# A change to a kernel

A Trainium2 kernel in raw Bass. Each change is traced through the code before it is run; then its result is given, and at the end why.

## The inputs

From the reference program:

~~~python
kernel_name = 'mk_cond_resid_d2_seqx_r4_99b236'
~~~

The reference program's inputs, by name, type and shape:

~~~text
x: float32 [32, 64, 1024]
itok_B_2_6: int32 [32]
condB_codebook: float32 [32]
L0_cond_W_gate: float32 [2752, 1024]
L0_cond_W_up: float32 [2752, 1024]
L0_cond_W_down: float32 [1024, 2752]
L0_cond_A_gate: float32 [1, 16, 16, 1024]
L0_cond_B_gate: float32 [1, 16, 2752, 16]
L0_cond_A_up: float32 [1, 16, 16, 1024]
L0_cond_B_up: float32 [1, 16, 2752, 16]
L0_cond_A_down: float32 [1, 16, 16, 2752]
L0_cond_B_down: float32 [1, 16, 1024, 16]
L1_cond_weight: float32 [1024, 1024]
L1_cond_scale_log: float32 [1024, 8, 1]
L1_cond_lora_A: float32 [64, 1024]
L1_cond_lora_B: float32 [1024, 64]
~~~

## The kernel

This version passes the check below. Parts that the changes do not touch are left out, as marked.

~~~python
import concourse.bass as bass
from concourse import mybir
from contextlib import ExitStack
F32 = mybir.dt.float32
F32R = mybir.dt.float32r
I32 = mybir.dt.int32
U8 = mybir.dt.uint8
ALU = mybir.AluOpType
ACT = mybir.ActivationFunctionType
AX = mybir.AxisListType
P = 128
BATCH, SEQ, H = 32, 64, 1024
F = 2752
RANK, NADAPT = 16, 16
LRANK = 64
NCODE = 32
TG = 512
NG = BATCH * SEQ // TG
BG = TG // SEQ
NPAIR = BG // 2
NB = 3
KT = H // P
NT = F // P
FREST = F - NT * P
FT = NT + 1
FC = 3
HT = H // P
HALF_TG = TG // 2
WARM = 11
EARLY = 6
UNIT = KT * P
# ... lines 32 to 37 stand in the diff
SLOTS = 4
LN_B = FT + HT
PIECES = [(256 * i, 256) for i in range(5)] + [(1280, 384), (1664, 384)]
QCOLS = sum(w for _, w in PIECES)
QW = max(w for _, w in PIECES)
NQ = len(PIECES) * NG
assert QCOLS * NG == KT * H and U_FFN % SLOTS == 0
NPIECE = len(PIECES)
BUFFERS = 2
MID = NCODE // 2
QSTEPS = 5 + 2 * (NCODE - 1) + 4
EXP_STEPS = 27
SETUP_STEPS = 4 + 10 + 2 * 5 + 1
HALF = float(0.5)
LOG2E = 1.4426950408889634
LN2_HI, LN2_LO = 0.693359375, -2.12194440e-4
EXP_POLY = [1.9875691500e-4, 1.3981999507e-3, 8.3334519073e-3, 4.1665795894e-2, 1.6666665459e-1,
            5.0000001201e-1]
ROUND = 12582912.0
def build(nc, x_in, idx_in, code_in, w_in, agu_in, bgu_in, ad_in, bd_in, qw_in, slog_in, qa_in, qb_in,
          mask_gu_in, out):
    ctx = ExitStack()
    with ctx:
        def sb(name, shape, dt=F32):
            return ctx.enter_context(nc.sbuf_tensor(name, shape, dt))
        def sem(name):
            return ctx.enter_context(nc.semaphore(name))
        def dram(name, shape):
            return nc.dram_tensor(name, shape, F32, kind="Internal").ap()
        agu_g = dram("agu_gathered", [NG, 2, P, 2, 4, KT * RANK])
        bgu_g = dram("bgu_gathered", [NG, FT, NPAIR, 2 * RANK, 2 * P])
# ... lines 69 to 77 left out
        w_hi = sb("w_hi", [P, SLOTS, UNIT], F32R)
        w_lo = sb("w_lo", [P, SLOTS, UNIT], F32R)
        w_raw = sb("w_raw", [P, 2, UNIT])
# ... lines 81 to 105 left out
        idx_f = x1[0:1, 0, TG - 2 * BATCH:TG].rearrange("p (a n) -> p a n", a=2)
        idx = sb("idx", [1, BATCH], I32)
        def f32(ap):
            return ap.bitcast(F32)
        w_first = gated[:, :, :].rearrange("p a n -> p (a n)")
        b_second = x_raw.rearrange("p a (b n) -> p (a b) n", n=2 * P)[:, 0:NB, :]
        HALVES = (slice(0, UNIT // 2), slice(UNIT // 2, UNIT))
        FIRST_PARTS = (slice(0, 1), slice(1, 2), slice(2, 4), slice(4, 6), slice(6, KT))
        e_all = x1[:, :, :].rearrange("p a n -> p (a n)").rearrange("p (b n) -> p b n", n=KT * H // P)
        e_scale, e_recip, sn, sr, sp_, s1, s2 = (e_all[:, i, :] for i in range(7))
        sx = e_scale
        def bank(name):
            return ctx.enter_context(nc.psum_tensor(name, [P, TG], F32))
        gate_ps = [bank("gate_ps0"), bank("gate_ps1")]
        up_ps = [bank("up_ps0"), bank("up_ps1")]
        t_wide = ctx.enter_context(nc.psum_tensor("t_wide", [P, 2 * TG], F32))
        t_ps = t_wide[:, 0:TG]
        out_ps = [t_wide[:, TG:2 * TG], bank("out_ps1")]
        td_ps = [t_ps, gate_ps[0]]
        code_ps = bank("code_ps")[:, 0:NCODE]
        idx_loaded, code_loaded, masks_loaded = sem("idx_loaded"), sem("code_loaded"), sem("masks_loaded")
        slog_loaded, scale_stored = sem("slog_loaded"), sem("scale_stored")
        a_gathered, b_gathered, d_gathered = sem("a_gathered"), sem("b_gathered"), sem("d_gathered")
        w_loaded = [sem("w_loaded0"), sem("w_loaded1")]
        x_loaded = [sem("x_loaded0"), sem("x_loaded1")]
        b_first_loaded = sem("b_first_loaded")
        w_first_loaded, a_first_rounded = sem("w_first_loaded"), sem("a_first_rounded")
        half_rounded, half_split = sem("half_rounded"), sem("half_split")
        zero_made, table_loaded, t_zeroed = sem("zero_made"), sem("table_loaded"), sem("t_zeroed")
        b_early_gathered, b_rest_gathered = sem("b_early_gathered"), sem("b_rest_gathered")
# ... lines 136 to 141 stand in the diff
        q_ab_rounded, q_ab_split = sem("q_ab_rounded"), sem("q_ab_split")
        x_first_loaded = [sem(f"x_first_loaded{i}") for i in range(len(FIRST_PARTS))]
        x1_loaded = sem("x1_loaded")
        exp_step = sem("exp_step")
        w_rounded, w_split = sem("w_rounded"), sem("w_split")
        x_rounded, x_split = sem("x_rounded"), sem("x_split")
        b_rounded, b_split = sem("b_rounded"), sem("b_split")
        silu_done, act_rounded = sem("silu_done"), sem("act_rounded")
        prod_done, act_split, evac_done = sem("prod_done"), sem("act_split"), sem("evac_done")
        t_masked_s, t_rounded_s, t_rest_s = sem("t_masked_s"), sem("t_rounded_s"), sem("t_rest_s")
        t_summed, t_lower = sem("t_summed"), sem("t_lower")
        t_hi_placed, t_lo_placed = sem("t_hi_placed"), sem("t_lo_placed")
        xsum_done = sem("xsum_done")
        x1_stored, x1_free = sem("x1_stored"), sem("x1_free")
        out_stored = [sem("out_stored0"), sem("out_stored1")]
        out_rest_stored = sem("out_rest_stored")
        unit_done, x_used, delta_done = sem("unit_done"), sem("x_used"), sem("delta_done")
        lora_done = sem("lora_done")
        q_step, weff_stored, piece_stored = sem("q_step"), sem("weff_stored"), sem("piece_stored")
        setup_step, idx_ready, scale_ready = sem("setup_step"), sem("idx_ready"), sem("scale_ready")
        def by_tile(w, slot):
            return w[:, slot, :].rearrange("p (k c) -> p k c", k=KT)
        def is_ad(at):
            return U_AD <= at < U_D
        NARROW = P // 2
        R0, R1, R2, R3 = (slice(32 * j, 32 * j + 32) for j in range(4))
        LEFT, RIGHT = slice(0, P), slice(P, 2 * P)
        B_LO_ROWS, B_LO_OF = slice(P // 2, P), slice(0, NB, 2)
        def lo_hi_place(t, pair):
            return t[R2 if pair % 2 == 0 else R3, 2 * (pair // 2), LEFT if pair % 2 == 0 else RIGHT]
# ... lines 172 to 175 left out
        def a_parts(c):
            for h, w in enumerate((w_hi, w_lo)):
                tiles = by_tile(w, c % SLOTS)
                hi, lo = tiles[:, :, 0:NARROW], tiles[:, :, NARROW:P]
                if is_ad(c):
                    raw = w_raw[:, c % 2, :].rearrange("p (h b k c) -> p h k b c", h=2, k=KT, c=RANK)[:, h, :, :, :]
                    yield hi.rearrange("p k (b c) -> p k b c", c=RANK), lo.rearrange("p k (b c) -> p k b c", c=RANK), raw
                else:
                    raw = w_raw[:, c % 2, :].rearrange("p (m h e k c) -> p h m k e c", m=2, h=2, k=KT, c=RANK)
                    for m in range(2):
                        rows = slice(2 * RANK * m, 2 * RANK * m + 2 * RANK)
                        yield (hi[:, :, rows].rearrange("p k (e c) -> p k e c", c=RANK),
                               lo[:, :, rows].rearrange("p k (e c) -> p k e c", c=RANK), raw[:, h, m, :, :, :])
        t_rest, t_lower_rows = gated[0:NARROW, 0, :], gated[0:NARROW, 1, :]
        def by_pair(t, s):
            return t[:, s * HALF_TG:(s + 1) * HALF_TG].rearrange("r (s n) -> r s n", s=2)
        def by_token(t, s, m):
            return t[0:NARROW, s * HALF_TG:(s + 1) * HALF_TG].rearrange("r (s m n) -> r s m n", s=2, n=SEQ)[:, :, m, :]
        def wide(row, s):
            return t_wide[row:row + NARROW, s * TG:(s + 1) * TG].rearrange("r (s w n) -> r s w n", s=2, w=2)
        def raw_by_tile(c, last):
            return w_raw[:, c % 2, :].rearrange("p (k c) -> p k c", k=KT)
        def loop(engine, end):
            return nc.Fori(0, end, engines=[engine.engine], hint_back_edge=True)
        block = ctx.enter_context(nc.Block())
        @block.sync
        def _(sp):
            def wait(semaphore, value):
                sp.wait_ge(semaphore, value)
                sp.nop(nofuse=True)
            def load_unit(c, half, src):
# ... lines 207 to 212 stand in the diff
                return ad_g[bass.ds(g, 1), s, :, :, :].rearrange("a p b n -> (a p) (b n)")
            def w_eff(o):
                return weff_d[:, :, o * P:(o + 1) * P]
            def load_x(m, j, src):
                wait(x_split, m - 1)
                sp.dma_start(x_raw[:, j % 2, :], src[:, j, :]).then_inc(x_loaded[j % 2], 16)
            def by_row(src, pairs):
                return src[:, :, pairs, :, :].rearrange("a t c r n -> r (a t c) n")
            def load_b(n, src, width):
                wait(b_split, n + 1)
                sp.dma_start(b_raw[R2, :, 0:width], by_row(src, slice(0, 3))).then_inc(b_loaded, 16)
                sp.dma_start(b_raw[R3, :, 0:width], by_row(src, slice(1, 4))).then_inc(b_loaded, 16)
                sp.dma_start(b_raw[R0, B_LO_OF, 0:width], by_row(src, slice(0, 4, 3))).then_inc(b_loaded, 16)
                sp.dma_start(b_raw[R1, B_LO_OF, 0:width], by_row(src, slice(0, 4, 3))).then_inc(b_loaded, 16)
                sp.dma_start(b_raw[0:64, 1, 0:width],
                             src[:, :, 1:3, :, :].rearrange("a t c r n -> (a t c r) n")).then_inc(b_loaded, 16)
            def adapter(g, b):
                return bass.ds(sp.value_load(idx[0:1, bass.ds(g * BG + b, 1)], min_val=0, max_val=NADAPT - 1), 1)
            def gather_a(g, s, b, one):
                sp.dma_start(agu_g[bass.ds(g, 1), bass.ds(s, 1), :, :, b, :].rearrange("a s p m n -> (a s p) m n"),
                             agu_in[one, :, :, :].rearrange("a p m n -> (a p) m n")).then_inc(a_gathered, 16)
            def gather_b(g, s, b, one, part=slice(0, FT), gathered=b_gathered):
                rows, pair = slice(b % 2 * RANK, b % 2 * RANK + RANK), bass.ds(s * 2 + b // 2, 1)
                sp.dma_start(bgu_g[bass.ds(g, 1), part, pair, rows, :].rearrange("a t c k n -> (a t) (c k) n"),
                             bgu_in[one, part, :, :].rearrange("a t k n -> (a t) k n")).then_inc(gathered, 16)
            def gather_d(g, s, b, one):
                rows, pair = slice(b % 2 * RANK, b % 2 * RANK + RANK), bass.ds(s * 2 + b // 2, 1)
                sp.dma_start(ad_g[bass.ds(g, 1), :, :, bass.ds(s * 4 + b, 1), :].rearrange("a t p b n -> (a t) p (b n)"),
                             ad_in[one, :, :, :].rearrange("a t p n -> (a t) p n")).then_inc(d_gathered, 16)
                sp.dma_start(bd_g[bass.ds(g, 1), :, pair, rows, :].rearrange("a t c k n -> (a t) (c k) n"),
                             bd_in[one, :, :, :].rearrange("a t k n -> (a t) k n")).then_inc(d_gathered, 16)
            sp.dma_start(idx_raw[:, :], idx_in).then_inc(idx_loaded, 16)
            for part, loaded in zip(FIRST_PARTS, x_first_loaded):
# ... lines 246 to 248 left out
                sp.dma_start(x_staged[:, part, :], x_in[0, :, part, :]).then_inc(loaded, 16)
            first += [adapter(0, b) for b in range(BG // 2, BG)]
            def load_a_first(s):
                c = U_A + s
                raw = w_raw[:, c % 2, :].rearrange("p (m b n) -> p m b n", m=2, b=BG // 2)
                wait(w_split, c - 1)
                for b in range(BG // 2):
                    sp.dma_start(raw[:, :, b, :],
                                 agu_in[first[s * (BG // 2) + b], :, :, :].rearrange("a p m n -> (a p) m n")).then_inc(w_loaded[c % 2], 16)
            load_a_first(0)
            load_a_first(1)
            def load_b_rows(raw, n, part, loaded):
                for b in part:
                    at = (R3 if b // 2 == 3 else R2).start + b % 2 * RANK
                    sp.dma_start(raw[at:at + RANK, min(b // 2, 2), :],
                                 bgu_in[first[b], n, :, :].rearrange("a r n -> (a r) n")).then_inc(loaded, 16)
            def copy_b(raw, copied):
                sp.dma_start(raw[R3, 0:2, :], raw[R2, 1:3, :]).then_inc(copied, 16)
                sp.dma_start(raw[R0, 0:2, :], raw[R2, 0:2, :]).then_inc(copied, 16)
                sp.dma_start(raw[R1, 0:2, :], raw[R2, 0:3:2, :]).then_inc(copied, 16)
            load_b_rows(b_raw, 0, range(BG), b_first_loaded)
            wait(x_split, 2)
            load_b_rows(b_second, 1, range(BG // 2), b_second_loaded)
            load_unit(5, 0, w_in[5 - U_P, :, :])
            wait(b_first_loaded, 16 * BG)
            copy_b(b_raw, b_loaded)
            load_b_rows(b_second, 1, range(BG // 2, BG), b_second_loaded)
            load_unit(6, 0, w_in[6 - U_P, :, :])
            wait(b_second_loaded, 16 * BG)
            copy_b(b_second, b_second_copied)
            for b in range(BG):
                if b == 1:
# ... lines 281 to 288 stand in the diff
                gather_b(0, b // 4, b % 4, first[b], slice(3, EARLY), b_early_gathered)
            def b_source(g, n):
                if n < FT:
                    return bgu_g[bass.ds(g, 1), n:n + 1, :, :, :]
                return bd_g[bass.ds(g, 1), n - FT:n - FT + 1, :, :, :]
            def ffn(g, last, first_group=False):
                half = g * (U_FFN // 2)
                def before(c):
                    if 41 <= c <= 5 + 2 * NT and c % 2 == 1:
                        q = (c - 5) // 2
                        load_b(g * LN_B + q, b_source(g, q), 2 * P)
                    if 52 <= c <= 73 and (c - 52) % 3 == 0:
                        n = FT + (c - 52) // 3
                        load_b(g * LN_B + n, b_source(g, n), P)
                    if 50 <= c <= 71 and (c - 50) % 3 == 0:
                        j = (c - 50) // 3
                        if last:
                            if j == 0:
                                wait(x1_stored, 16 * HT)
                            load_x((g + 1) * KT + j, j, x1_d[0, :, :, :])
                        else:
                            load_x((g + 1) * KT + j, j, x_in[bass.ds(g + 1, 1), :, :, :].rearrange("a p k n -> (a p) k n"))
                def unit(c):
# ... lines 312 to 317 stand in the diff
                        load_unit(c, half, w_in[c - U_P - FC, :, :])
                    elif last:
                        load_unit(c, half, w_eff(c - U_FFN))
                    elif c < U_FFN + U_A:
                        load_unit(c, half, w_in[c - U_FFN, :, :])
                    elif c < U_FFN + SLOTS:
                        load_unit(c, half, a_gu(g + 1, c - U_FFN - U_A))
                    else:
                        load_unit(c, half, w_in[c - U_FFN - U_P, :, :])
# ... lines 327 to 335 stand in the diff
                                wait(b_early_gathered, 16 * BG)
                            if first_group and i == 0 and k == 2 * (EARLY - 2):
                                wait(b_rest_gathered, 16 * BG)
                            load_b(g * LN_B + q,
                                   bgu_g[bass.ds(g, 1), bass.ds(q, 1), :, :, :], 2 * P)
                        if k % 4 == 1:
                            gather_d(g, i, k // 4, adapter(g, i * 4 + k // 4))
                        if k % 4 == 3 and not last:
                            one = adapter(g + 1, i * 4 + k // 4)
                            gather_a(g + 1, i, k // 4, one)
                            gather_b(g + 1, i, k // 4, one)
                        if first_group and i == 0 and k < BG:
                            gather_b(0, k // 4, k % 4, first[k], slice(EARLY, FT), b_rest_gathered)
                if first_group:
                    for i in range(2):
                        pairs(i)
                else:
                    with loop(sp, 2) as i:
                        pairs(i)
                wait(d_gathered, (g + 1) * (2 * 16 * BG))
                for c in range(40, U_FFN):
                    unit(c)
                if not last:
                    wait(a_gathered, (g + 1) * (16 * BG))
                for c in range(U_FFN, U_FFN + SLOTS):
                    if last:
                        wait_w_eff(c - U_FFN)
                    unit(c)
                if not last:
                    wait(b_gathered, (g + 1) * (16 * BG))
                    load_b((g + 1) * LN_B, b_source(g + 1, 0), 2 * P)
                    unit(U_FFN + 4)
                    unit(U_FFN + 5)
                    unit(U_FFN + 6)
                    load_b((g + 1) * LN_B + 1, b_source(g + 1, 1), 2 * P)
                    unit(U_FFN + 7)
# ... lines 372 to 374 left out
            def second(g, last):
                half = NG * (U_FFN // 2) + g * (HT // 2)
                def store(o, cols=slice(0, TG), extra=0, stored=None):
                    wait(evac_done, (NG + g) * HT + (o + 1 + BUFFERS + extra))
                    sp.dma_start(out[bass.ds(g, 1), o, :, cols].rearrange("a p n -> (a p) n"),
                                 x1[:, o % 2, cols]).then_inc(stored or out_stored[o % 2], 16)
                def load(c):
                    if c < HT:
                        wait_w_eff(c)
                    load_unit(c, half, w_eff(c % HT))
                load(SLOTS)
                load(SLOTS + 1)
# ... lines 387 to 390 left out
                for o in range(HT):
# ... lines 392 to 396 left out
                    c = SLOTS + 2 + o
                    if c < (HT if last else HT + SLOTS):
                        load(c)
                    if o < KT // 2 and not last:
                        part = slice(2 * o, 2 * o + 2)
                        sp.dma_start(x_staged[:, part, :],
                                     x1_d[bass.ds(g + 1, 1), :, part, :].rearrange("a p k n -> (a p) k n")).then_inc(x1_loaded, 16)
            ffn(0, False, True)
            with loop(sp, NG - 2) as g:
                ffn(g + 1, False)
            ffn(NG - 1, True)
            for credited in out_stored:
                sp.sem_inc(credited, 16)
            with loop(sp, NG - 1) as g:
# ... lines 411 to 416 left out
        def _(pool):
            def wait(semaphore, value):
                pool.wait_ge(semaphore, value)
                pool.nop(nofuse=True)
            def load_adapter(g, i, raw=q_b):
                at, width = PIECES[i]
                for rows in (slice(0, LRANK), slice(LRANK, 2 * LRANK)):
                    pool.dma_start(q_a[rows, :], qa_in[:, bass.ds(g * 8 + at // 256, 1), :].rearrange("r a n -> r (a n)")).then_inc(q_ab_loaded, 16)
# ... lines 425 to 482 left out
            def row(g, i, r):
                at, width = PIECES[i]
                return scale_row[r:r + 1, bass.ds(g * QCOLS + at, width)].to_broadcast([P, width])
            def load_piece(g, i):
                at, width = PIECES[i]
                pool.dma_start(q_w[:, 0:width], qw_in[:, bass.ds(g * QCOLS + at, width)]).then_inc(q_loaded, 16)
# ... lines 489 to 499 left out
                    after = (g, i + 1) if i + 1 < NPIECE else (g + 1, 0)
                    wait(delta_done, n + 1)
                    load_adapter(*after)
                    wait(q_step, n * QSTEPS + (3 + QSTEPS))
                    load_piece(*after)
            def finish(g, last, i):
                n, (at, width) = g * NPIECE + i, PIECES[i]
                wait(q_step, n * QSTEPS + 2 * QSTEPS)
                if i + 1 < NPIECE:
                    load_scale(g, i + 1)
                elif not last:
                    load_scale(g + 1, 0)
                pool.dma_start(weff_flat[:, bass.ds(g * QCOLS + at, width)], q_out[:, 0:width]).then_inc(weff_stored, 16)
                wait(weff_stored, n * 16 + 16)
                pool.sem_inc(piece_stored, 1)
            def ffn(g, last):
                for i in range(5):
                    fetch_after(g, last, i)
                    finish(g, last, i)
                for i in range(5, NPIECE):
                    fetch_after(g, last, i)
                    for j in range((i - 5) * 4, (i - 5) * 4 + 4):
                        store_x1(g * HT + j, j, x1_d[bass.ds(g, 1), :, j, :].rearrange("a p n -> (a p) n"))
                    finish(g, last, i)
            wait(x_split, KT)
            load_piece(0, 0)
            load_scale(0, 0)
            with loop(pool, NG - 1) as g:
                ffn(g, False)
            ffn(NG - 1, True)
        @block.scalar
# ... lines 531 to 538 stand in the diff
                else:
                    done = copy(by_tile(w_hi, c % SLOTS), raw_by_tile(c, last))
                done.then_inc(w_rounded, 1)
            def round_x1(g, j):
                act.wait_ge(evac_done, (NG * HT + g * HT) + (j + 1 + BUFFERS))
                copy(x_hi[:, j, :], x_staged[:, j, :]).then_inc(x_rounded, 1)
            def round_b(n, width):
                act.wait_ge(b_loaded, 16 * (5 * n - 4))
                copy(b_stack[:, :, 0:width], b_raw[:, :, 0:width]).then_inc(b_rounded, 1)
            def round_ab(n, width, raw=q_b):
                act.wait_ge(q_ab_loaded, n * 64 + 64)
                copy(qa_stack[:, :], q_a[:, :]).then_inc(q_ab_rounded, 1)
                copy(qb_hi[:, 0:width], raw[:, 0:width]).then_inc(q_ab_rounded, 1)
            def lower_gu(g, s):
                act.wait_ge(unit_done, g * U_FFN + (U_A + s + 1))
                copy(by_pair(t_lower_rows, s), wide(NARROW, s)[:, :, 0, :]).then_inc(t_lower, 1)
            def round_gu(g, s):
                act.wait_ge(t_summed, 11 * g + 3 * s + 3)
                for m in range(2):
                    nc.scalar.activation(by_token(t_rounded, s, m), by_token(t_rest, s, m), ACT.Copy,
                                         scale=mask_gu[0:NARROW, BG // 2 + m:BG // 2 + m + 1]).then_inc(t_rounded_s, 1)
            def place_hi(g, s):
                act.wait_ge(t_rounded_s, 5 * g + 2 * s + 2)
                for m in range(2):
                    source = f32(by_pair(t_rounded[32 * m:32 * m + 32, :], s))
                    t = t_gu[:, m, :, :]
                    last = copy(t[R0, 0:2, LEFT] if s == 0 else t[R1, 1:3, RIGHT], source)
                    if s == 0 or m == 0:
                        for p in range(2):
                            last = copy(lo_hi_place(t, 2 * s + p), source[:, p, :])
                last.then_inc(t_hi_placed, 1)
            def place_d(g):
                for h in range(2):
                    copy(t_lower_rows[:, h * HALF_TG:(h + 1) * HALF_TG], td_ps[h][NARROW:P, 0:HALF_TG]).then_inc(t_lower, 1)
                act.wait_ge(t_masked_s, 3 * g + 3)
                copy(t_rounded[0:NARROW, :], t_masked[0:NARROW, :]).then_inc(t_rounded_s, 1)
                act.wait_ge(t_rounded_s, 5 * g + 5)
                halves = t_d[:, :, :].rearrange("r a n -> r (a n)").rearrange("r (a n) -> r a n", a=2)
                for p in range(2):
                    source = f32(t_rounded[32 * p:32 * p + 32, :].rearrange("r (s p n) -> r s p n", s=2, p=2)[:, :, p, :])
                    copy(t_d[(R2, R3)[p], B_LO_OF, (LEFT, RIGHT)[p]], source)
                    last = copy((halves[R1, :, 0:P], halves[R0, :, 2 * P:3 * P])[p], source)
                last.then_inc(t_hi_placed, 1)
            def silu_pair(q, k):
                act.wait_ge(act_split, q + 1)
                nc.scalar.activation(gated[:, k % 2, :], gate_ps[k % 2][:, :], ACT.Silu).then_inc(silu_done, 1)
            def round_act(q, k, dst):
                act.wait_ge(prod_done, q + 1 + BUFFERS)
                copy(dst, gated[:, k % 2:k % 2 + 1, :]).then_inc(act_rounded, 1)
            for c in (U_G0, U_UP0):
                act.dma_start(w_raw[:, c, :], w_in[c, :, :]).then_inc(w_loaded[c], 16)
            act.wait_ge(zero_made, 1)
            nc.scalar.activation(amax[:, :], amax[:, :], ACT.Silu).then_inc(table_loaded, 1)
            for part, loaded in zip(FIRST_PARTS, x_first_loaded):
                act.wait_ge(loaded, 16)
                for j in range(part.start, part.stop):
                    copy(x_hi[:, j, :], x_staged[:, j, :]).then_inc(x_rounded, 1)
                if part.start < 2:
                    act.wait_ge(w_loaded[part.start], 16)
                    for half in HALVES:
                        copy(w_hi[:, part.start, half], w_raw[:, part.start, half]).then_inc(half_rounded, 1)
                if part.start == 4:
                    act.dma_start(w_first, w_in[4 - U_P, :, :]).then_inc(w_first_loaded, 16)
            for c in (U_A, U_A + 1):
                act.wait_ge(w_loaded[c % 2], 16 * (1 + BG // 2))
                for hi, _, raw in a_parts(c):
                    copy(hi, raw).then_inc(a_first_rounded, 1)
# ... lines 606 to 612 stand in the diff
                if first:
                    act.wait_ge(w_first_loaded, 16)
                    copy(w_hi[:, 0, :], w_first).then_inc(w_rounded, 5)
                    act.wait_ge(w_split, 5)
                else:
                    round_unit(4, half)
                    round_b(g * LN_B, 2 * P)
                    done(U_UP0)
                    round_unit(5, half)
                lower_gu(g, 0)
                round_gu(g, 0)
                lower_gu(g, 1)
                if first:
                    act.wait_ge(t_zeroed, 1)
                place_hi(g, 0)
                round_gu(g, 1)
                if first:
                    act.wait_ge(b_loaded, 16 * 3)
                    act.wait_ge(b_first_last_copied, 16 * 2)
                    copy(b_stack[:, :, :], b_raw[:, :, :]).then_inc(b_rounded, 1)
                place_hi(g, 1)
                if first:
                    round_unit(5, half)
                round_unit(6, half)
                act.wait_ge(lora_done, g * FT + 1)
                if first:
                    act.wait_ge(b_second_copied, 16 * 3)
                    act.wait_ge(b_second_last_copied, 16 * 2)
                    copy(b_stack[:, :, :], b_second).then_inc(b_rounded, 1)
                else:
                    round_b(g * LN_B + 1, 2 * P)
                silu_pair(g * FT, 0)
# ... lines 645 to 651 stand in the diff
                    act.wait_ge(lora_done, g * FT + q + 1)
                def begin_piece(n, width):
                    act.wait_ge(setup_step, SETUP_STEPS)
                    act.wait_ge(delta_done, n + 1)
                    act.wait_ge(q_step, n * QSTEPS + QSTEPS)
# ... lines 657 to 662 stand in the diff
                        act.wait_ge(b_third_last_copied, 16 * 2)
                        round_b(2, 2 * P)
                        silu_pair(1, 1)
                    for k in range(8):
# ... lines 667 to 673 stand in the diff
                            q = i * 4 + (1 + k // 2)
                            if not ahead or k > 1:
                                paired(q)
# ... lines 677 to 683 stand in the diff
                            round_act(g * FT + q, 1 + k // 2, act_hi[:, bass.ds(q, 1), :])
                        if k == 4:
                            round_ab(g * NPIECE + i + 1, PIECES[at + 1][1])
                if first:
                    pairs(0, 0, (3,), True)
                    with loop(act, 3) as i:
                        pairs(i + 1, 0)
                else:
                    with loop(act, 4) as i:
                        pairs(i, 0)
                pairs(4, 4, (7,))
                done(44)
                round_unit(48, half)
                paired(NT)
                act.wait_ge(act_split, g * FT + NT + 1)
                nc.scalar.activation(gated[FREST:P, 1, :], gate_ps[1][0:FREST, :], ACT.Silu).then_inc(silu_done, 1)
                act.wait_ge(prod_done, g * FT + FT + BUFFERS)
                copy(act_hi[0:FREST, NT, :], gated[0:FREST, 1, :]).then_inc(act_rounded, 1)
                for v in (45, 46):
                    done(v)
                    round_unit(v + 4, half)
                done(47)
# ... lines 706 to 712 stand in the diff
                            j = it * 4 + k // 3
                            act.wait_ge(x_loaded[(k // 3) % 2], 16 * (g * 4 + it * 2 + (k // 3 // 2 + 1)))
                            act.wait_ge(xsum_done, g * HT + (j + 1))
                            copy(x_hi[:, slice(j, j + 1), :], x_raw[:, (k // 3) % 2:(k // 3) % 2 + 1, :]).then_inc(x_rounded, 1)
                        act.wait_ge(unit_done, base + it * 12 + (U_D + 1 + k))
                        if k % 3 == 0:
                            round_b(g * LN_B + it * 4 + (FT + k // 3), P)
                        round_unit(52 + it * 12 + k, half, last)
# ... lines 721 to 727 stand in the diff
                        for k in range(KT - 1):
                            act.wait_ge(x_used, g * (KT - 1) + (k + 1))
                            round_x1(g, k)
                    act.wait_ge(unit_done, base + (v + 1))
                    if v == HT - 1 and not last:
                        round_x1(g, v)
                    if v < HT - SLOTS or not last:
                        round_unit(SLOTS + v, half, True)
            opening(0, True)
            gate_up(0, True)
            with loop(act, NG - 1) as g:
                down(g, False)
                opening(g + 1)
                gate_up(g + 1)
            down(NG - 1, True)
            with loop(act, NG - 1) as g:
                second(g, False)
            second(NG - 1, True)
        @block.vector
        def _(dve):
            def step(n, ins):
                ins.then_inc(setup_step, 1)
                dve.wait_ge(setup_step, n)
            nc.vector.memset(amax[:, :], 0.0)
            nc.vector.memset(f32(t_rounded[:, :]), 0.0).then_inc(zero_made, 1)
            for credited in (prod_done, act_split, evac_done):
                dve.sem_inc(credited, BUFFERS)
            dve.sem_inc(b_split, 1)
            dve.sem_inc(q_step, QSTEPS)
            dve.wait_ge(idx_loaded, 16)
# ... lines 758 to 763 left out
            def split_unit(c, u, last=False):
                dve.wait_ge(w_rounded, u + 1)
                if not last and (is_ad(c) or is_a(c % U_FFN)):
                    for hi, lo, raw in a_parts(c):
                        done = nc.vector.tensor_tensor(lo, raw, f32(hi), ALU.subtract)
                else:
                    done = nc.vector.tensor_tensor(by_tile(w_lo, c % SLOTS), raw_by_tile(c, last),
                                                   f32(by_tile(w_hi, c % SLOTS)), ALU.subtract)
                done.then_inc(w_split, 1)
            def split_x(m, j, at, staged=False):
                dve.wait_ge(x_rounded, m + 1)
                src = x_staged[:, j:j + 1, :] if staged else x_raw[:, j % 2:j % 2 + 1, :]
                nc.vector.tensor_tensor(x_lo[:, at, :], src, f32(x_hi[:, at, :]),
# ... lines 777 to 810 left out
            for j in range(KT):
                split_x(j, j, slice(j, j + 1), staged=True)
                if j < 2:
                    for n, half in enumerate(HALVES):
                        dve.wait_ge(half_rounded, 2 * j + n + 1)
                        nc.vector.tensor_tensor(w_lo[:, j, half], w_raw[:, j, half], f32(w_hi[:, j, half]),
                                                ALU.subtract).then_inc(w_split if n else half_split, 1)
            halves = 0
            for c in (U_A, U_A + 1):
# ... lines 820 to 823 left out
                last.then_inc(w_split, 1)
# ... lines 825 to 908 left out
            def join_gu(g, s):
                dve.wait_ge(unit_done, g * U_FFN + (U_A + s + 1))
# ... lines 911 to 978 left out
            def opening(g, first=False):
                base = g * U_FFN
                def done(v):
                    dve.wait_ge(unit_done, base + (v + 1))
                done(U_G0)
                if first:
                    dve.wait_ge(w_rounded, 5)
                    nc.vector.tensor_tensor(w_lo[:, 0, :], w_first, f32(w_hi[:, 0, :]), ALU.subtract).then_inc(w_split, 1)
# ... lines 987 to 1016 left out
            def gate_up(g, first=False):
                base = g * U_FFN
                def done(v):
                    dve.wait_ge(unit_done, base + (v + 1))
                def pairs(i, at, b_first=(), ahead=False):
# ... lines 1022 to 1025 left out
                    for k in range(8):
# ... lines 1027 to 1029 left out
                        if k % 2 == 1:
# ... lines 1031 to 1035 left out
                            elif not ahead or k > 1:
                                product(g * FT + q, 1 + k // 2)
                                split_b(g * LN_B + q + 1, 2 * P)
                            split_act(g * FT + q, 1 + k // 2, bass.ds(q, 1))
                        if not at:
                            share(steps, k, 8)
                        elif k < 6:
# ... lines 1043 to 1060 left out
                for v in (45, 46):
                    done(v)
                    split_unit(v + 4, base + v + 4)
                done(47)
                place_d(g)
                split_unit(51, base + 51)
            def down(g, last):
                base = g * U_FFN
# ... lines 1069 to 1085 left out
            def second(g, last):
                base = NG * U_FFN + g * HT
                m = (NG + 1) * KT + g * KT
                for v in range(HT):
# ... lines 1090 to 1105 left out
                    if v < HT - SLOTS or not last:
                        split_unit(SLOTS + v, base + SLOTS + v, True)
# ... lines 1108 to 1118 left out
        def _(pe):
# ... lines 1120 to 1124 left out
            def unit(slot, out_ap, moving, start=True, stop=False, tiles=KT, wait=None, mark=None):
                for k in range(tiles):
# ... lines 1127 to 1131 left out
                    last = three(out_ap, w_hi[0:n, slot, cols], w_lo[0:n, slot, cols], m_hi, m_lo,
# ... lines 1133 to 1136 left out
            def stacked(out_ap, slot, k, stop=False):
                cols = slice(k * P, (k + 1) * P)
                mm(out_ap, w_hi[:, slot, cols], act_hi[:, NT, :], start=False, stop=False)
# ... lines 1140 to 1153 left out
            def gate(base, c, q, k):
                pe.wait_ge(w_split, base + c + 1)
                pe.wait_ge(prod_done, q + 1)
                unit(c % SLOTS, gate_ps[k % 2][:, :], x_moving).then_inc(unit_done, 1)
            def up(base, c, k):
                pe.wait_ge(w_split, base + c + 1)
                unit(c % SLOTS, up_ps[k % 2][:, :], x_moving).then_inc(unit_done, 1)
# ... lines 1161 to 1164 left out
            def first_units():
                gate0, up0 = (U_G0, gate_ps[0]), (U_UP0, up_ps[0])
                def piece(c, out_ap, at, n):
# ... lines 1168 to 1170 left out
                    for k, cols in tiles:
                        pe.wait_ge(x_rounded, k + 1)
                        mm(out_ap[:, :], w_hi[:, c, cols], x_hi[:, k, :], start=k == 0, stop=False)
                    if early:
                        pe.wait_ge(half_split, c + 1)
                    else:
                        pe.wait_ge(w_split, c + 1)
                    for k, cols in tiles:
                        mm(out_ap[:, :], w_lo[:, c, cols], x_hi[:, k, :], start=False, stop=False)
                    for k, cols in tiles:
                        pe.wait_ge(x_split, k + 1)
                        last = mm(out_ap[:, :], w_hi[:, c, cols], x_lo[:, k, :], start=False, stop=False)
# ... lines 1183 to 1191 left out
            def next_units(g):
                base = g * U_FFN
                pe.wait_ge(w_split, base + (U_G0 + 1))
                pe.wait_ge(prod_done, g * FT + 1)
                unit(U_G0 % SLOTS, gate_ps[0][:, :], x_moving,
                     wait=lambda k: pe.wait_ge(x_split, g * KT + (k + 1))).then_inc(unit_done, 1)
                up(base, U_UP0, 0)
            def ffn(g, last_group):
                base = g * U_FFN
                pe.wait_ge(evac_done, g * HT + 1)
                for s in range(2):
                    pe.wait_ge(w_split, base + (U_A + s + 1))
                    for h, w in enumerate((w_hi, w_lo)):
# ... lines 1205 to 1229 left out
                for s in range(FC):
                    c = U_AD + s
                    pe.wait_ge(w_split, base + c + 1)
                    for k in range(min(KT, FT - s * KT)):
# ... lines 1234 to 1236 left out
                        for h, w in enumerate((w_hi, w_lo)):
                            cols = slice(h * HALF_TG, (h + 1) * HALF_TG)
                            if t < NT:
                                last = mm(td_ps[h][:, :], w[:, c % SLOTS, tile], act_both[:, t:t + FT + 1:FT, cols],
                                          start=t == 0, stop=False)
                            else:
                                last = mm(td_ps[h][:, 0:HALF_TG], w[:, c % SLOTS, tile], act_hi[:, NT, cols],
                                          start=False, stop=True)
                    last.then_inc(unit_done, 1)
                with loop(pe, 2) as it:
                    for k in range(12):
# ... lines 1248 to 1251 left out
                        pe.wait_ge(w_split, base + it * 12 + (c + 1))
                        if s == 0:
                            pe.wait_ge(evac_done, n + 1)
                        last = unit(c % SLOTS, out_ps[jj % 2][:, :], lambda k: act_moving(s * KT + k), start=s == 0,
                                    tiles=min(KT, NT - s * KT))
                        if s == 2:
                            last = stacked(out_ps[jj % 2][:, :], c % SLOTS, NT - s * KT)
# ... lines 1259 to 1268 left out
            def second(g, last):
                base = NG * U_FFN + g * HT
                for o in range(HT):
                    pe.wait_ge(w_split, base + o + 1)
                    pe.wait_ge(evac_done, g * HT + (NG * HT + o + 1))
                    def wait(k):
                        pe.wait_ge(x_split, NG * KT + g * KT + (k + 1))
# ... lines 1276 to 1278 left out
                    if last and o == HT - 1:
                        for h in range(2):
                            cols = slice(h * HALF_TG, (h + 1) * HALF_TG)
                            unit(o % SLOTS, (out_ps[o % 2], gate_ps[0])[h][:, cols], lambda k: (x_hi[:, k, cols], x_lo[:, k, cols]),
                                 stop=True).then_inc(unit_done, 1)
                    else:
                        unit(o % SLOTS, out_ps[o % 2][:, :], x_moving, stop=True, wait=wait if o == 0 else None,
# ... lines 1286 to 1296 left out
def kernel(**inputs):
# ... lines 1298 to 1331 left out
    arrays = {
# ... lines 1333 to 1335 left out
        "w_in": units,
# ... lines 1337 to 1355 left out
~~~

## The check

Each version is built for the chip and then run in the instruction-level simulator with its race detector on. The run must end, and the outputs must be finite and agree with the reference within bounds. A version can fail by a data race, a semaphore race, a deadlock, NaN or inf, wrong values, a read of memory that it has not written, or a refusal by the build. The simulator fills memory that was never written with NaN and refuses most reads of bytes that still belong to an earlier tile.

## Change 1, to the kernel above

~~~diff
--- before.py
+++ after.py
@@ -32,6 +32,7 @@
 U_G0, U_UP0, U_A, U_P = 0, 1, 2, 2
 U_M = U_P + 2 * NT
 MORE_LOADS = BG // 2 - 1
+F_PAIRS = 18
 U_AD = U_M + 1
 U_D = U_AD + FC
 U_FFN = U_D + FC * HT
@@ -136,6 +137,7 @@
         b_third_loaded, b_third_last_copied = sem("b_third_loaded"), sem("b_third_last_copied")
         b_second_loaded, b_second_copied = sem("b_second_loaded"), sem("b_second_copied")
         b_first_last_copied, b_second_last_copied = sem("b_first_last_copied"), sem("b_second_last_copied")
+        pair_loaded = sem("pair_loaded")
         b_loaded, q_loaded, q_ab_loaded = sem("b_loaded"), sem("q_loaded"), sem("q_ab_loaded")
         q_scale_loaded = sem("q_scale_loaded")
         q_begun = sem("q_begun")
@@ -207,6 +209,9 @@
                 if half is not None:
                     wait(w_split, half * 2 + (c - 1))
                 sp.dma_start(w_raw[:, c % 2, :], src).then_inc(w_loaded[c % 2], 16)
+            def load_two(c, half, src):
+                wait(w_split, half * 2 + c)
+                sp.dma_start(w_raw[:, 0:2, :], src.rearrange("a p n -> p a n")).then_inc(pair_loaded, 16)
             def a_gu(g, s):
                 return agu_g[bass.ds(g, 1), s, :, :, :, :].rearrange("a p m b n -> (a p) (m b n)")
             def a_d(g, s):
@@ -281,8 +286,6 @@
                     wait(b_split, 2)
                     load_b_rows(b_raw, 2, range(BG), b_third_loaded)
                     load_unit(7, 0, w_in[7 - U_P, :, :])
-                if b == 3:
-                    load_unit(8, 0, w_in[8 - U_P, :, :])
                 if b == 5:
                     wait(b_third_loaded, 16 * BG)
                     copy_b(b_raw, b_loaded)
@@ -312,6 +315,9 @@
                     before(c)
                     if U_AD <= c < U_D:
                         load_unit(c, half, a_d(g, c - U_AD))
+                    elif c < 8 + 2 * F_PAIRS:
+                        if c % 2 == 0:
+                            load_two(c, half, w_in[c - U_P:c - U_P + 2, :, :])
                     elif c < U_D:
                         load_unit(c, half, w_in[c - U_P, :, :])
                     elif c < U_FFN:
@@ -327,9 +333,8 @@
                 def pairs(i):
                     for k in range(16):
                         done = first_group and i == 0 and k == 0
-                        if not done:
-                            load_unit(8 + k, half + i * 8,
-                                      w_in[bass.ds(i * 16 + (8 + k - U_P), 1), :, :].rearrange("a p n -> (a p) n"))
+                        if k % 2 == 0:
+                            load_two(8 + k, half + i * 8, w_in[bass.ds(i * 16 + (8 + k - U_P), 2), :, :])
                         if k % 2 == 0 and not done:
                             q = i * 8 + (2 + k // 2)
                             if first_group and i == 0 and k == 2:
@@ -531,8 +536,12 @@
         def _(act):
             def copy(dst, src):
                 return nc.scalar.activation(dst, src, ACT.Copy)
+            def round_two(c, pairs_before, k):
+                act.wait_ge(pair_loaded, 16 * (pairs_before + (k // 2 + 1)))
+                copy(by_tile(w_hi, c % SLOTS), raw_by_tile(c, False)).then_inc(w_rounded, 1)
             def round_unit(c, half, last=False):
-                act.wait_ge(w_loaded[c % 2], 16 * (half + (c // 2 + 1 + MORE_LOADS - (c % 2 == 0))))
+                less = F_PAIRS if c >= 8 + 2 * F_PAIRS and not last else 0
+                act.wait_ge(w_loaded[c % 2], 16 * (half + (c // 2 + 1 + MORE_LOADS - less - (c % 2 == 0))))
                 if not last and (is_ad(c) or is_a(c % U_FFN)):
                     for hi, _, raw in a_parts(c):
                         done = copy(hi, raw)
@@ -606,7 +615,7 @@
                 if c == U_A:
                     round_ab(0, PIECES[0][1], q_b_first)
             def opening(g, first=False):
-                base, half = g * U_FFN, g * (U_FFN // 2)
+                base, half = g * U_FFN, g * (U_FFN // 2 - F_PAIRS)
                 def done(v):
                     act.wait_ge(unit_done, base + (v + 1))
                 done(U_G0)
@@ -645,7 +654,7 @@
                 round_act(g * FT, 0, act_hi[:, 0:1, :])
                 round_unit(7, half)
             def gate_up(g, first=False):
-                base, half = g * U_FFN, g * (U_FFN // 2)
+                base, half = g * U_FFN, g * (U_FFN // 2 - F_PAIRS)
                 def done(v):
                     act.wait_ge(unit_done, base + (v + 1))
                 def paired(q):
@@ -657,6 +666,11 @@
                     nc.scalar.activation(q_delta[:, 0:width], t_ps[:, 0:width], ACT.Copy, scale=HALF)
                     copy(q_acc2[:, 0:width], code[:, MID:MID + 1].to_broadcast([P, width]))
                     copy(q_acc[:, 0:width], code[:, 0:1].to_broadcast([P, width])).then_inc(q_begun, 1)
+                def round_next(i, at, k):
+                    if 8 + at * 8 + k < 8 + 2 * F_PAIRS:
+                        round_two(8 + at * 8 + k, g * F_PAIRS + i * 4, k)
+                    else:
+                        round_unit(8 + at * 8 + k, half + F_PAIRS)
                 def pairs(i, at, b_first=(), ahead=False):
                     if ahead:
                         paired(1)
@@ -667,7 +681,7 @@
                         late = k in b_first
                         act.wait_ge(unit_done, base + i * 8 + (5 + k))
                         if not late:
-                            round_unit(8 + at * 8 + k, half + (i - at) * 4)
+                            round_next(i, at, k)
                         if k == 0:
                             begin_piece(g * NPIECE + i, 256)
                         if k % 2 == 1:
@@ -677,7 +691,7 @@
                             if late:
                                 round_b(g * LN_B + q + 1, 2 * P)
                                 silu_pair(g * FT + q, 1 + k // 2)
-                                round_unit(8 + at * 8 + k, half + (i - at) * 4)
+                                round_next(i, at, k)
                             elif not ahead or k > 1:
                                 silu_pair(g * FT + q, 1 + k // 2)
                                 round_b(g * LN_B + q + 1, 2 * P)
@@ -706,7 +720,7 @@
                 place_d(g)
                 round_unit(51, half)
             def down(g, last):
-                base, half = g * U_FFN, g * (U_FFN // 2)
+                base, half = g * U_FFN, g * (U_FFN // 2 - F_PAIRS) - (F_PAIRS if last else 0)
                 for it in range(2):
                     for k in range(12):
                         if k % 3 == 2:
@@ -721,7 +735,7 @@
                         if k == 7 and not (last and it):
                             round_ab(g * NPIECE + it + 6, PIECES[(it + 6) % NPIECE][1])
             def second(g, last):
-                base, half = NG * U_FFN + g * HT, NG * (U_FFN // 2) + g * (HT // 2)
+                base, half = NG * U_FFN + g * HT, NG * (U_FFN // 2 - F_PAIRS) + g * (HT // 2)
                 for v in range(HT):
                     if v == HT - 1 and not last:
                         act.wait_ge(x1_loaded, g * (16 * KT // 2) + 16 * KT // 2)
~~~

### Trace

1. Hunks in order.
 - Constants: `F_PAIRS = 18`.
 - New semaphore `pair_loaded`.
 - SP `load_two`: one DMA fills both slots of `w_raw` after `w_split >= half*2 + c`, and increments `pair_loaded` by 16.
 - The early load of unit 8 at `b == 3` is removed.
 - SP `unit(c)`: below `8 + 2 * F_PAIRS`, even c loads a pair and odd c loads nothing.
 - SP `pairs(i)`: even k loads a pair; the skip for the first trip goes away.
 - ACT: `round_two` waits on `pair_loaded`; `round_unit` subtracts `less`.
 - ACT `opening`, `gate_up`, `down`, `second`: `half` is rebased on `U_FFN // 2 - F_PAIRS`.
 - ACT `round_next(i, at, k)` chooses `round_two` or `round_unit(..., half + F_PAIRS)`, and is called in both places of `pairs`.

2. Constants. BG = 8, NG = 4, NT = 21, FT = 22, KT = HT = 8, so U_M = 2 + 42 = 44, U_AD = 45, U_D = 48, U_FFN = 72. MORE_LOADS = 3. The paired units are 8 to 43: 36 units, 18 pairs, 18 units fewer per group on each of `w_loaded[0]` and `w_loaded[1]`.

3. Does `load_two` overwrite raw data still in use? Unit c-2 sits in slot 0 and c-1 in slot 1. In group 0, c = 8 waits `w_split >= 8`, so units 0 to 7 are split. c = 24 is i = 1, k = 0: `half*2` is 16 and the wait is 16 + 8 = 24. c = 42 waits 42, so unit 41 is split. `split_unit` waits `w_rounded` first, so the ACT read has ended as well. Both slots are free each time.

4. Contents. `w_in[c - U_P:c - U_P + 2]` rearranged to "p a n" has shape [128, 2, 1024], matching `w_raw[:, 0:2, :]`. Even c lands in slot 0 and odd c in slot 1, which `raw_by_tile` reads by `c % 2`. For c = 42 the rows are 40 and 41. Dim 0 on the SBUF side is the partition and the last dim is contiguous, so the DMA is ordinary.

5. Can two DMAs on `pair_loaded` mix their counts? The Trainium skill's DMA page warns that two in-flight DMAs sharing one semaphore can satisfy a wait too early. Here the pair at c + 2 waits for unit c + 1 to be split, which follows a wait for the full 16 of pair c. At most one is in flight, so each threshold has one meaning.

6. Does delaying a load behind the split of c-1 make a cycle with the b loads? `load_b(n)` comes after `load_two(2n + 4)`. ACT rounds b number n after unit 2n + 5, whose bytes that pair has already brought. `load_b(n)` needs `split_b(n-1)`, which needs only units up to 2n + 3 rounded. For n = 18, the pair 40/41 is issued, then `load_b(18)`, then the pair 42/43. In the late case k = 3, `round_b(3)` comes before unit 11; `load_b(3)` follows the pair 10/11. No printed line closes a cycle here. Some DVE ordering is left out.

7. Removed load of unit 8. It now comes at `pairs(0)`, k = 0, after the gather loop. Unit 7 and `copy_b(b_raw, b_loaded)` are issued inside that loop, so what ACT requires before rounding unit 8 on the SP side is already queued. Only time is lost.

8. ACT pair thresholds. Group 0, i = 0, k = 0: 16 * 1. i = 2, k = 4: unit 28, 16 * (8 + 3) = 176; unit 28 is in pair (28 - 8)/2 + 1 = 11, which agrees. i = 4, at = 4, k = 3: unit 43, 16 * (16 + 2) = 288, pair 18. Group 1 adds 18 pairs. These match.

9. Loads credited to `w_loaded[0]` in group 0 before unit 44: unit 0 gives 1, unit 2 gives four from `load_a_first(0)`, unit 4 goes to `w_first` and gives none, unit 6 gives 1. Total 6. Units 8 to 42 now give none. Unit 44, from `load_unit(c, half, w_in[c - U_P, :, :])`, is the seventh, for a value of 112.

10. What does ACT wait for at unit 44? In `pairs(4, 4, (7,))`, k = 4, c is 8 + 32 + 4 = 44, and `44 < 44` is false. The call is `round_unit(44, half + F_PAIRS)` with half = 0, hence 18. Inside, `less = F_PAIRS if c >= 8 + 2 * F_PAIRS and not last` is 18, since `last` is False. The wait is 16 * (18 + 22 + 1 + 3 - 18 - 1) = 16 * 25 = 400. The available value is 112. The added `F_PAIRS` cancels `less`, leaving the threshold of the older scheme, where units 8 to 42 gave 18 more loads.

11. Might the count grow to 400 while ACT waits? The next load into slot 0 is unit 46, whose SP wait is `w_split >= 45`, that is, unit 44 split. The split waits `w_rounded >= 45`, which only ACT's copy of unit 44 produces. ACT, SP and DVE therefore stop. PE then waits on `b_split` for b number 20, which ACT rounds only after unit 44. No other printed line increments `w_loaded[0]` here; the initial ACT loads are already counted.

12. Cross-check of the formula at a neighbour: `round_unit(48, half)` asks for 16 * (0 + 24 + 1 + 3 - 18 - 1) = 144, nine loads. Loads 44, 46 and 48 on top of six give nine. So the rebased accounting is right without the extra 18, and units 44 to 47 are the ones off; unit 45 would ask for 26 * 16 against 8 * 16.

13. Remaining `half` values. `down` in a non-last group at c = 72 asks 18g + 36 + 1 + 3 - 18 - 1 = 18g + 21; group 0 supplies 6 + 14 + 1 = 21. In the last group `less` is 0 and half is reduced by 18, giving the same number. `opening(1)` at c = 6 asks 18 + 3 + 1 + 3 - 1 = 24, and 20 loads plus units 72, 74, 76, 78 give 24. These are consistent.

14. Weighing. Reuse of `w_raw`, pair contents and pair counts hold on the printed lines. The wait at unit 44 of the first group cannot be met on any schedule, and comes before any output is written. The forecast is a hang with ACT at `w_loaded[0] >= 400`, SP at `w_split >= 45` and DVE at `w_rounded >= 45`.

Verdict before the run: it deadlocks (chance of passing: 3 in 100).

### Result

The version deadlocked.

~~~text
DeadlockException: Deadlock detected!
simulate(): machine quiescent with 32 timeline(s) still parked — deadlock:
  core 0 I-3452: parked on SemWait { wait: SyncWait { sync_type: semaphore, id: 171, ant_name: Some("q_step"), wait_mode: sem_ge_reg, wait_value: None, wait_reg: Some("Pool_tmp_3449") }, receive_overhead_ns: 8 }
  core 0 I-4178: parked on SemWait { wait: SyncWait { sync_type: semaphore, id: 108, ant_name: Some("w_loaded0"), wait_mode: sem_ge_imm, wait_value: Some(400), wait_reg: None }, receive_overhead_ns: 8 }
  core 0 I-6057: parked on SemWait { wait: SyncWait { sync_type: semaphore, id: 143, ant_name: Some("w_rounded"), wait_mode: sem_ge_imm, wait_value: Some(45), wait_reg: None }, receive_overhead_ns: 7 }
[cut]
~~~

## Trying a fix

Step 10 found this fault: I-4178 is parked on `w_loaded0` for 400, while only 112 can arrive. I-6057's `w_rounded` 45 is the split behind it. The `half + F_PAIRS` in `round_next` cancels `less`; the repair must pass `half`, which also mends units 45 to 47.

~~~diff
--- before.py
+++ after.py
@@ -671,5 +671,5 @@
                         round_two(8 + at * 8 + k, g * F_PAIRS + i * 4, k)
                     else:
-                        round_unit(8 + at * 8 + k, half + F_PAIRS)
+                        round_unit(8 + at * 8 + k, half)
                 def pairs(i, at, b_first=(), ahead=False):
                     if ahead:
~~~

Unit 44 now asks for 16 * 7 = 112 and unit 45 for 16 * 8 = 128, which are the loads issued by then; each later group adds 18 on both sides. Units 46 and 47 follow, and unit 48 already agreed. The later groups, `down` and `second` never ran, so a slip hidden there or in left-out lines remains possible, but their printed counts agree, and each pair load follows the split of the previous one. Chance of passing: 90 in 100.

The patched version passed the check.

The run confirms that plain `half` lets unit 44 proceed and that later groups, `down` and `second` end with correct outputs; it was not run on a chip. The patch cures the fault and adds no ordering: it lowers a threshold to the loads actually issued, and keeps the paired loads whole. `round_next` is shared by units 44 to 47, so no other place needs mending.

## Why change 1 failed

The deciding rule is the arithmetic of the code: a threshold must not exceed the increments that can arrive while the wait holds, and it must count every load whose bytes the waiter then reads, unless another wait already covers that load. Before the change, units 8 to 42 gave `w_loaded[0]` 18 loads beside the other seven, so the same threshold was met.

A chip would likely hang too: no increment can come, and the Trainium skill's page on debugging hangs names unsatisfiable semaphore waits as a usual cause.

The trace in hindsight. The forecast was right, by the true cause. Steps 10 and 11 decided it and hold, and step 12 had already shown that the formula is right without the extra 18.

Step 6 left open a cycle through unprinted DVE order, and step 7 treated the removed early load as lost time only. The patched version keeps both arrangements and ends, so neither deadlocks in the simulator. The same pass supports the slot reuse of step 3 and the rebased `half` values of step 13.

To carry over. When some loads move to a new semaphore, recount every remaining wait on the old one from the first unit after the moved range on. Check that a correction inside the helper, here `less`, is not undone by an offset at the call.
